# A change to a kernel

A Trainium2 kernel in raw Bass. Each change is traced through the code before it is run; then its result is given, and at the end why.

## The inputs

The reference program's inputs, by name, type and shape:

~~~text
x: float32 [16, 256, 256]
itok_B_0_6: int32 [16]
L0_cond_down_w: float32 [8, 256, 128]
L0_cond_down_b: float32 [8, 128]
L0_cond_up_w: float32 [8, 128, 256]
L0_cond_up_b: float32 [8, 256]
L0_cond_ln_g: float32 [8, 256]
L0_cond_ln_b: float32 [8, 256]
L0_ffn_gate_w: float32 [256, 8]
L0_ffn_gate_b: float32 [8]
L0_ffn_sh_w1: float32 [256, 1024]
L0_ffn_sh_b1: float32 [1024]
L0_ffn_sh_w2: float32 [1024, 256]
L0_ffn_sh_b2: float32 [256]
L0_ffn_ew1: float32 [8, 256, 1024]
L0_ffn_eb1: float32 [8, 1024]
L0_ffn_ew2: float32 [8, 1024, 256]
L0_ffn_eb2: float32 [8, 256]
~~~

## The kernel

This version passes the check below. Parts that the changes do not touch are left out, as marked.

~~~python
import itertools
from contextlib import ExitStack
import concourse.bass as bass
from concourse import mybir
F32 = mybir.dt.float32
F16 = mybir.dt.float16
I32 = mybir.dt.int32
U32 = mybir.dt.uint32
ALU = mybir.AluOpType
ACT = mybir.ActivationFunctionType
AX = mybir.AxisListType
B, S, D = 16, 256, 256
NE, I = 8, 1024
P = 128
NP = B // 2
TS = 256
NF = 2 * B * S // TS
NX = NF - 1 + NE
CAP = B * S + TS
ROWS = NE * CAP + TS
RH = 2 * D + 8
EXPMASK = 0x7F800000
TINY = 1e-30
NOWHERE = 1 << 20
NM = NE + 4
FIRST = -7
NS = 4 * NP
def base(p):
    return 7 * p // 2 + FIRST
def at(s, o):
    return [p for p in range(NP) if s - base(p) == o]
UNITS = [(NE, 0), (NE, 1)] + [(e, m) for e in range(NE) for m in range(2)]
NU = len(UNITS)
EARLY = 4
START = [-6, -2, 24, 27]
PACE = 8
def early(s, d):
    return [u for u in range(EARLY) if s == START[u] + d]
def late(n, c, d):
    return [u for u in range(EARLY, NU) if 4 * n + c - PACE * (u - EARLY) == d]
def adaln_moe(nc, x, xt, ids, wpack, vecs, gnb, gate_w, gate_b, w1, w2, b1, b2, out):
    ctx = ExitStack()
    with ctx:
        def sb(name, shape, dt):
            return ctx.enter_context(nc.sbuf_tensor(name, shape, dt))
        def sem(name):
            return ctx.enter_context(nc.semaphore(name))
        xs_d = nc.dram_tensor("xs_rows", (ROWS, RH // 2), I32, kind="Internal").ap()
        wreg = sb("wreg", [P, NE * 4096], F32)
        hf = sb("hf", [P, 4, 512], F32)
        hh = sb("hh", [P, 2, 4096], F16)
        hl = sb("hl", [P, 2, 4096], F16)
        stage = sb("stage", [P, 2, 2048], F32)
        xT16 = sb("xT16", [P, 3, 2048], F16)
        b2w = sb("b2w", [P, 2, 2, D], F32)
        b2t = sb("b2t", [P, 3, D], F32)
        b2s = sb("b2s", [P, D], F32)
        prm = sb("prm", [P, NE + 1, 16], F32)
        prme = sb("prme", [P, 3, 16], F32)
        ident = sb("ident", [P, P], F32)
        b1t = sb("b1t", [P, NE + 1, 8], F32)
        mxa = sb("mxa", [P, NM], F32)
        sm = sb("sm", [P, 20], F32)
        xgm = sb("xgm", [P, 6, 2, 4], F32)
        wsel = sb("wsel", [P, 4, 3, 2], F32)
        etab = sb("etab", [1, 4 * NX + NE], I32)
        we = wreg[:, :].bitcast(F16)
        weu = we.rearrange("p (e m h n) -> p e m h n", e=NE, m=2, h=2)
        wsh = weu[:, NE - 1, :, :, :]
        def carve(first, end, *sizes):
            ends = list(itertools.accumulate(sizes, initial=first))
            assert ends[-1] <= end, (ends[-1], end)
            return [wreg[:, a:a + n] for a, n in zip(ends, sizes)]
        SLOT = [4096 * i for i in range(NE + 1)]
        xT_, wpk_, zT_, st_, mv_, rs_, gnb_t, gw_, gwh_, gb, mxs, mxd, onesf, idt_, ones_, tri_, half = carve(
            SLOT[2], SLOT[3], 1536, 1540, 512, 24, 16, 48, 32, 16, 16, NE, NM, NM, P, B, 64, 64, 4)
        ups_, gbs_, Mp_, r_iota, base_, Lg_, MX_, EX_, ix_, MQ_, PQ_, pos_, rw_, mgs = carve(
            SLOT[3], SLOT[4], 768, 2048, 64, NE, 16, 64, 64, 64, 64, 128, 64, 24, 32, 4)
        yb_, k_iota, e_iota, j_iota, ltri_, t0_, t3_, zpad_, ge_ = carve(
            SLOT[4], 19408, 2048, NX, NE, 16, 64, 5 * NE, 2 * NX, RH, 128)
        xr_, acc_ = carve(19408, SLOT[7], 3120, 6144)
        tg_, = carve(SLOT[3] + 3500, SLOT[4], NX * NE)
        xT = xT_.rearrange("p (s n) -> p s n", s=3)
        wpk = wpk_[:, 0:1539].rearrange("p (s n) -> p s n", s=3)
        zT = zT_.rearrange("p (s n) -> p s n", s=2)
        st = st_.rearrange("p (i a) -> p i a", a=6)
        mv = mv_.rearrange("p (r i a) -> p r i a", r=2, a=2)
        rs = rs_.rearrange("p (r k i) -> p r k i", r=2, k=6)
        gw = gw_.rearrange("p (k e) -> p k e", k=2)
        gwh = gwh_.bitcast(F16).rearrange("p (k n) -> p k n", k=2)
        idt = idt_[0:1, :].bitcast(I32)
        ups = ups_.rearrange("p (s d) -> p s d", s=3)
        gbs = gbs_.rearrange("p (s q d) -> p s q d", s=4, q=2)
        yb = yb_.rearrange("p (r b n) -> p r b n", r=2, b=2)
        ones, tri = ones_.bitcast(F16), tri_.bitcast(F16)
        Mp = Mp_.bitcast(F16).rearrange("p (r k e) -> p r k e", r=2, e=NE)
        base16 = base_.bitcast(F16)[0:1, 0:32].rearrange("p (i e) -> p i e", e=NE)
        Lg, MX, EX = (a.rearrange("p (r i e) -> p r i e", r=2, e=NE) for a in (Lg_, MX_, EX_))
        ix8 = ix_.bitcast(U32).rearrange("p (r i e) -> p r i e", r=2, e=NE)
        MQ = MQ_.rearrange("p (r i q e) -> p r i q e", r=2, q=2, e=NE)
        PQ = PQ_.rearrange("p (i q e) -> p i q e", q=2, e=NE)
        pos = pos_.bitcast(I32).rearrange("p (r i q) -> p r i q", r=3, q=2)
        rw = rw_.rearrange("p (k i) -> p k i", i=4)
        xr = xr_.bitcast(F16).rearrange("p (r i n) -> p r i n", r=3, n=RH)
        acc = acc_.rearrange("p (r i d) -> p r i d", r=6, d=D)
        zpad = zpad_.bitcast(F16).rearrange("p (j n) -> p j n", j=2)
        ltri = ltri_[0:1, :].rearrange("p (a b) -> p a b", b=NE)
        t0 = t0_[0:1, :].rearrange("p (k e) -> p k e", e=NE)
        t3 = t3_[0:1, :].rearrange("p (k n) -> p k n", n=NX)
        ge = ge_[0:1, :].rearrange("p (a b) -> p a b", b=16)
        tg = tg_[0:1, :].rearrange("p (a b) -> p a b", b=NE)
        H = [ctx.enter_context(nc.psum_tensor(f"H{i}", [P, 512], F32)) for i in range(4)]
        Y = [ctx.enter_context(nc.psum_tensor(f"Y{i}", [P, 512], F32)) for i in range(2)]
        U = ctx.enter_context(nc.psum_tensor("U", [P, 512], F32))
        Z = ctx.enter_context(nc.psum_tensor("Z", [P, 512], F32))
        XS, XI, XM = sm[:, 0:1], sm[:, 1:2], sm[:, 2:3]
        HI_, TMP, WI, HB = sm[:, 3:4], sm[:, 4:5], sm[:, 5:6], sm[:, 6:7]
        XN, GM, TMP2 = sm[:, 7:8], sm[:, 8:9], sm[:, 9:10]
        small_max = sm[0:NM, 10:11]
        GS, GI, LS = sm[:, 11:12], sm[:, 14:15], sm[:, 15:16]
        M = H[3]
        LG = M[:, 0:64].rearrange("p (i n) -> p i n", i=4)
        RANK = M[:, 64:96].rearrange("p (i e) -> p i e", e=NE)
        COUNT = M[:, 96:104]
        def bound(u):
            return (M if u < 2 else U)[:, 0:P]
        def part(u):
            return sm[:, 16 + u % 2:17 + u % 2]
        def scale_of(u):
            return sm[:, 12 + u % 2:13 + u % 2]
        def unit_dst(u):
            ex, m = UNITS[u]
            return wsh[:, m, :, :] if ex == NE else weu[:, ex, m, :, :]
        def xT16_of(p):
            return xT16[:, p % 3, :].rearrange("p (a t) -> p a t", a=4)
        def xTe_of(n):
            return xT16[:, (0, 0, 2)[n % 3], (n % 3 == 1) * 1024:(n % 3 == 1) * 1024 + 1024].rearrange("p (a t) -> p a t", a=4)
        b2f = xT16[:, 1, 0:1024].bitcast(F32).rearrange("p (j d) -> p j d", j=2)
        hhw = hh[:, 1, 2048:3072].bitcast(F32).rearrange("p (j d) -> p j d", j=2)
        hlw = hl[:, 1, 2048:3072].bitcast(F32).rearrange("p (j d) -> p j d", j=2)
        def yo_of(n):
            return (hhw, hlw)[n % 2]
        def acc_of(b):
            return acc[:, b // 2 % 6, 2 * (b % 2):2 * (b % 2) + 2, :]
        def yb_of(b):
            return yb[:, b // 2 % 2, b % 2, :]
        def bc(ap, shape):
            return ap.broadcast_to(shape)
        d_small, d_ids, d_sc, d_add, d_pad = (sem("d_" + n) for n in ("small", "ids", "sc", "add", "pad"))
        d_b2s = sem("d_b2s")
        d_x = [sem(f"d_x{i}") for i in range(12)]
        d_xT, d_wp, d_up = ([sem(f"d_{n}{i}") for i in range(3)] for n in ("xT", "wp", "up"))
        d_gb = [sem(f"d_gb{i}") for i in range(4)]
        d_tr = [sem(f"d_tr{i}") for i in range(3)]
        d_row = [sem(f"d_row{i}") for i in range(3)]
        d_out = [sem(f"d_out{i}") for i in range(6)]
        d_st = [sem(f"d_st{i}") for i in range(2)]
        d_xe, d_b2 = ([sem(f"d_{n}{i}") for i in range(3)] for n in ("xe", "b2"))
        d_me = [sem(f"d_me{i}") for i in range(6)]
        p_mxr, p_mxb, p_sum, p_cnt = (sem("p_" + n) for n in ("mxr", "mxb", "sum", "cnt"))
        p_z, p_up, p_lg, p_rank, p_h, p_y = (sem("p_" + n) for n in ("z", "up", "lg", "rank", "h", "y"))
        pe_h, pe_y = sem("pe_h"), sem("pe_y")
        a_z, a_n, a_xh, a_ex, a_g, a_hh, a_sum, a_high = (sem("a_" + n) for n in ("z", "n", "xh", "ex", "g", "hh", "sum", "high"))
        ae_g, ae_prm, ae_b2 = sem("ae_g"), sem("ae_prm"), sem("ae_b2")
        v_own = sem("v_own")
        v_mxs, v_mxd, v_xs, v_gate, v_const, v_zpad = (sem("v_" + n) for n in ("mxs", "mxd", "xs", "gate", "const", "zpad"))
        v_y, v_rs, v_t, v_xl, v_L, v_M, v_sc, v_pos, v_meta = (sem("v_" + n) for n in ("y", "rs", "t", "xl", "L", "M", "sc", "pos", "meta"))
        v_lo, v_acc, v_scale, v_low, v_ptab, v_etab = (sem("v_" + n) for n in ("lo", "acc", "scale", "low", "ptab", "etab"))
        ve_lo, v_yo, v_sel = (sem("v_" + n) for n in ("elo", "yo", "sel"))
        q_set, q_ident, q_tri, q_iota = (sem("q_" + n) for n in ("set", "ident", "tri", "iota"))
        q_xb, q_xn, q_acc, q_tok, q_b2 = (sem("q_" + n) for n in ("xb", "xn", "acc", "tok", "b2"))
        q_root, v_var = sem("q_root"), sem("v_var")
        out_rows = out.rearrange("b s d -> (b s) d")
        def scattered(eng):
            for i in range(3):
                eng.wait_ge(d_row[i], 16 * 8 * len(range(i, NP, 3)))
        def stored(eng):
            for i in range(6):
                eng.wait_ge(d_out[i], 32 * len(range(i, NP, 6)))
        def stage_source(u):
            ex, m = UNITS[u]
            dst = stage[:, u % 2, :]
            if m == 0:
                return w1[ex].rearrange("(k p) n -> p k n", p=P), dst.rearrange("p (k n) -> p k n", k=2)
            return w2[ex].rearrange("(k p) n -> p k n", p=P), dst.rearrange("p (k n) -> p k n", k=8)
        def sync_program(sp):
            def load_x(b):
                if b >= 12:
                    sp.wait_ge(d_out[b // 2 % 6], 32)
                sp.dma_start(acc_of(b), x[b].rearrange("(j p) d -> p j d", p=P)).then_inc(d_x[b % 12], 16)
            def load_xT(b):
                if b >= 3:
                    sp.wait_ge(p_z, b - 2)
                sp.dma_start(xT[:, b % 3, :], xt[b].rearrange("p k n -> p (k n)")).then_inc(d_xT[b % 3], 16)
            def load_adapter(b):
                if b >= 3:
                    sp.wait_ge(p_up, b - 2)
                    sp.wait_ge(q_xb, b - 2)
                r = sp.value_load(idt[0:1, b:b + 1], min_val=0, max_val=NE - 1)
                sp.dma_start(wpk[:, b % 3, :], wpack[bass.ds(r, 1), :, :].rearrange("a p n -> p (a n)")).then_inc(d_wp[b % 3], 16)
                sp.dma_start(ups[:, b % 3, :], vecs[bass.ds(r, 1), 0:D].broadcast_to([P, D])).then_inc(d_up[b % 3], 16)
            def load_gb(b):
                if b >= 4:
                    sp.wait_ge(q_xn, b - 3)
                r = sp.value_load(idt[0:1, b:b + 1], min_val=0, max_val=NE - 1)
                sp.dma_start(gbs[:, b % 4, :, :].rearrange("p q d -> p (q d)"), vecs[bass.ds(r, 1), D:3 * D].broadcast_to([P, 2 * D])).then_inc(d_gb[b % 4], 16)
            def turn_rows(p):
                sp.wait_ge(v_xl, p + 1)
                if p >= 3:
                    sp.wait_ge(p_h, 8 * (p - 2))
                    sp.wait_ge(p_lg, p - 2)
                for i in range(4):
                    sp.dma_start_transpose(xT16_of(p)[:, :, i * P:(i + 1) * P], xr[:, p % 3, i, 0:2 * D]).then_inc(d_tr[p % 3], 16)
            def load_stage(u):
                if u >= 2:
                    sp.wait_ge(v_low, u - 1)
                src, dst = stage_source(u)
                sp.dma_start(dst, src).then_inc(d_st[u % 2], 16)
            def store_out(b):
                sp.wait_ge(v_acc, b + 1)
                sp.dma_start(out[b].rearrange("(j p) d -> p j d", p=P), acc_of(b)).then_inc(d_out[b // 2 % 6], 16)
            def pad(e):
                r = sp.value_load(etab[0:1, 4 * NX + e:4 * NX + e + 1], min_val=0, max_val=ROWS - TS)
                sp.dma_start(xs_d[bass.ds(r, TS), :].rearrange("(j p) n -> p j n", p=P), zpad[:, :, :].bitcast(I32)).then_inc(d_pad, 16)
            def load_rows(n):
                if n == 0:
                    scattered(sp)
                    sp.wait_ge(d_pad, 16 * (NE + 1))
                if n < 3:
                    sp.wait_ge(p_h, 8 * (NP - 1))
                    sp.wait_ge(p_lg, NP - 1)
                else:
                    sp.wait_ge(pe_h, 4 * (n - 2))
                r = sp.value_load(etab[0:1, NX + n:NX + n + 1], min_val=0, max_val=ROWS - TS)
                sp.dma_start_transpose(xTe_of(n), xs_d[bass.ds(r, TS), 0:D].bitcast(F16)).then_inc(d_xe[n % 3], 16)
                if n >= 6:
                    sp.wait_ge(d_add, 32 * (n - 5))
                sp.dma_start(xgm[:, n % 6, :, :], xs_d[bass.ds(r, TS), D:RH // 2].bitcast(F32).rearrange("(j p) d -> p j d", p=P)).then_inc(d_me[n % 6], 16)
                if n >= 3:
                    sp.wait_ge(q_b2, 3 * (n - 2))
                e = sp.value_load(etab[0:1, n:n + 1], min_val=0, max_val=NE - 1)
                sp.dma_start(b2t[:, n % 3, :], b2[bass.ds(e, 1), :].broadcast_to([P, D])).then_inc(d_b2[n % 3], 16)
            sp.dma_start(idt[:, :], ids.rearrange("(a b) -> a b", a=1)).then_inc(d_ids, 16)
            load_xT(0)
            sp.wait_ge(d_ids, 16)
            load_adapter(0)
            load_x(0)
            load_xT(1)
            load_adapter(1)
            load_x(1)
            load_gb(0)
            load_gb(1)
            load_xT(2)
            load_adapter(2)
            load_x(2)
            load_x(3)
            for s in range(FIRST, NS):
                for p in at(s, -2):
                    if p >= 2:
                        load_x(2 * p)
                        load_x(2 * p + 1)
                    for b in range(max(3, 2 * p), 2 * p + 2):
                        load_xT(b)
                        load_adapter(b)
                for p in at(s, -1):
                    if p:
                        load_gb(2 * p)
                        load_gb(2 * p + 1)
                for p in at(s, 6):
                    turn_rows(p)
                if s >= 6 and s % 2 == 0:
                    store_out((s - 6) // 2)
                for u in range(2, EARLY):
                    if s == START[u] - 1:
                        load_stage(u)
                if s == 0:
                    sp.wait_ge(v_zpad, 1)
                    sp.dma_start(xs_d[NE * CAP:ROWS, :].rearrange("(j p) n -> p j n", p=P), zpad[:, :, :].bitcast(I32)).then_inc(d_pad, 16)
                    sp.dma_start(b2s[:, :], b2[NE:NE + 1, :].broadcast_to([P, D])).then_inc(d_b2s, 16)
                if s == 26:
                    sp.wait_ge(v_ptab, 1)
                    for e in range(NE):
                        pad(e)
                if s == 27:
                    sp.wait_ge(v_etab, 1)
                if s == 30:
                    for n in range(2):
                        load_rows(n)
            load_stage(EARLY)
            for b in range(B - 3, B):
                store_out(b)
            for n in range(NX + 1):
                if n + 2 < NX:
                    load_rows(n + 2)
                for c in range(4):
                    for u in late(n, c, -8):
                        load_stage(u)
            sp.wait_ge(d_add, 32 * NX)
        def gpsimd_program(pool):
            pool.memset(ident[:, :], 0.0).then_inc(q_set, 1)
            pool.memset(ones[:, :], 1.0).then_inc(q_set, 1)
            pool.memset(onesf[:, :], 1.0).then_inc(q_set, 1)
            pool.memset(half[:, :], -0.5).then_inc(q_set, 1)
            pool.wait_ge(q_set, 4)
            pool.affine_select(out=ident[:, :], in_=ident[:, :], compare_op=ALU.not_equal, fill=1.0, base=0,
                               pattern=[[-1, P]], channel_multiplier=1).then_inc(q_ident, 1)
            pool.affine_select(out=tri[:, :], in_=ones[:, :], compare_op=ALU.is_gt, fill=0.0, base=0,
                               pattern=[[1, P]], channel_multiplier=-1).then_inc(q_tri, 1)
            pool.iota(t3_[:, 0:NX].bitcast(I32), pattern=[[1, NX]], base=0, channel_multiplier=0).then_inc(q_iota, 1)
            def xb(b):
                pool.wait_ge(d_up[b % 3], 16 * (b // 3 + 1))
                pool.wait_ge(d_x[b % 12], 16 * (b // 12 + 1))
                if b >= 4:
                    pool.wait_ge(v_xl, b // 2 - 1)
                    pool.wait_ge(q_acc, b - 3)
                    pool.wait_ge(a_xh, b // 2 - 1)
                pool.tensor_tensor(yb_of(b).rearrange("p (j d) -> p j d", j=2), acc_of(b),
                                   bc(ups[:, b % 3, :].unsqueeze(1), [P, 2, D]), ALU.add).then_inc(q_xb, 1)
            def root(p):
                pool.wait_ge(v_var, p + 1)
                pool.tensor_tensor(rs[:, p % 2, 1, :], rs[:, p % 2, 0, :], half[:, :], ALU.pow).then_inc(q_root, 1)
            def rows(b):
                pool.wait_ge(v_t, b + 1)
                y = yb_of(b).rearrange("p (j d) -> p j d", j=2)
                pool.tensor_tensor(y, y, bc(gbs[:, b % 4, 1:2, :], [P, 2, D]), ALU.add).then_inc(q_xn, 1)
            def residual(b):
                pool.wait_ge(q_xn, b + 1)
                pool.tensor_tensor(acc_of(b), acc_of(b), yb_of(b).rearrange("p (j d) -> p j d", j=2), ALU.add).then_inc(q_acc, 1)
            def tokens(p):
                if p >= 3:
                    pool.wait_ge(d_row[p % 3], 16 * 8 * (p // 3))
                pool.iota(xr[:, p % 3, :, 2 * D + 6:RH].bitcast(I32), pattern=[[P, 4], [0, 1]], base=512 * p, channel_multiplier=1).then_inc(q_tok, 1)
            def scatter(p, i):
                pool.wait_ge(v_pos, p + 1)
                pool.wait_ge(v_meta, p + 1)
                pool.wait_ge(v_xl, p + 1)
                pool.wait_ge(q_tok, p + 1)
                for q in range(2):
                    pool.indirect_dma_start(xs_d, bass.IndirectOffsetOnAxis(pos[:, p % 3, i, q:q + 1], 0), xr[:, p % 3, i, :].bitcast(I32), None).then_inc(d_row[p % 3], 16)
            for s in range(FIRST, NS):
                for p in at(s, 11):
                    scatter(p, 2)
                    scatter(p, 3)
                for p in at(s, 3):
                    root(p)
                for p in at(s, 5):
                    rows(2 * p)
                    rows(2 * p + 1)
                for p in at(s, 0):
                    xb(2 * p)
                for p in at(s, 1):
                    xb(2 * p + 1)
                for p in at(s, 6):
                    residual(2 * p)
                    residual(2 * p + 1)
                    tokens(p)
                for p in at(s, 10):
                    scatter(p, 0)
                    scatter(p, 1)
            def weigh_bias(n):
                pool.wait_ge(v_sel, n + 1)
                pool.wait_ge(d_b2[n % 3], 16 * (n // 3 + 1))
                if n >= 2:
                    pool.wait_ge(v_yo, n - 1)
                for j in range(2):
                    pool.tensor_scalar(b2w[:, n % 2, j, :], b2t[:, n % 3, :], wsel[:, n % 4, 0, j:j + 1], None, ALU.mult).then_inc(q_b2, 1)
                pool.wait_ge(q_b2, 3 * n + 2)
                pool.wait_ge(ae_b2, 2 * n + 2)
                pool.tensor_tensor(b2w[:, n % 2, :, :], b2w[:, n % 2, :, :], b2f[:, :, :], ALU.add).then_inc(q_b2, 1)
            def add_rows(n):
                pool.wait_ge(v_yo, n + 1)
                if n:
                    pool.wait_ge(d_add, 32 * n)
                for j in range(2):
                    pool.indirect_dma_start(out_rows, bass.IndirectOffsetOnAxis(xgm[:, n % 6, j, 3:4].bitcast(I32), 0), yo_of(n)[:, j, :],
                                            None, bounds_check=B * S - 1, oob_is_err=False, compute_op=ALU.add).then_inc(d_add, 16)
            weigh_bias(0)
            stored(pool)
            for n in range(1, NX):
                weigh_bias(n)
                add_rows(n - 1)
            add_rows(NX - 1)
        def scalar_program(act):
            def load_shared(m):
                src, dst = stage_source(m)
                act.dma_start(dst, src).then_inc(d_st[m], 16)
            for dst, src in ((gnb_t[:, :], gnb.rearrange("t e (a c) -> (t e a) c", c=32)),
                             (b1t[:, :, :], b1),
                             (gw[:, :, :], gate_w.rearrange("(k p) e -> p k e", p=P)),
                             (gb[:, :], gate_b.rearrange("(a e) -> a e", a=1).broadcast_to([P, NE]))):
                act.dma_start(dst, src, allow_slow_non_contiguous=True).then_inc(d_small, 16)
            load_shared(0)
            def relu(b):
                act.wait_ge(p_z, b + 1)
                if b >= 2:
                    act.wait_ge(p_up, b - 1)
                act.activation(zT[:, b % 2, :], Z[:, 0:256], ACT.Relu, bias=wpk[:, b % 3, 512:513]).then_inc(a_z, 1)
            def norm(p):
                act.wait_ge(v_rs, p + 1)
                r = rs[:, p % 2, :, :]
                for i in range(4):
                    y = yb[:, p % 2, i // 2, i % 2 * D:(i % 2 + 1) * D]
                    act.activation(y, y, ACT.Identity, bias=r[:, 5, i:i + 1], scale=r[:, 4, i:i + 1]).then_inc(a_n, 1)
            def high_rows(p):
                act.wait_ge(q_xn, 2 * p + 2)
                act.wait_ge(v_xs, 1)
                if p >= 3:
                    act.wait_ge(d_row[p % 3], 16 * 8 * (p // 3))
                    act.wait_ge(d_tr[p % 3], 16 * 4 * (p // 3))
                act.activation(xr[:, p % 3, :, 0:D], yb[:, p % 2, :, :].rearrange("p b (j d) -> p (b j) d", j=2), ACT.Copy, scale=XS).then_inc(a_xh, 1)
            def exps(p):
                act.wait_ge(v_sc, p + 1)
                act.activation(EX[:, p % 2, :, :], EX[:, p % 2, :, :], ACT.Exp).then_inc(a_ex, 1)
            def unit_out_free(u):
                ex, m = UNITS[u]
                if m == 0 and ex == 2:
                    act.wait_ge(v_xl, NP)
                    act.wait_ge(q_acc, B)
                    act.wait_ge(p_up, B)
                    act.wait_ge(v_etab, 1)
                    act.wait_ge(d_pad, 16 * (NE + 1))
                    scattered(act)
                if m == 0 and ex == 4:
                    stored(act)
                if m == 0 and ex == NE - 1:
                    act.wait_ge(p_y, B)
            def unit_sums(u):
                unit_out_free(u)
                act.wait_ge(d_st[u % 2], 16 * (u // 2 + 1))
                if u >= 2:
                    act.wait_ge(p_sum, u - 1)
                act.activation(unit_dst(u)[:, 0, :], stage[:, u % 2, :], ACT.Abs, accum_out=part(u)).then_inc(a_sum, 1)
            def unit_high(u):
                act.wait_ge(a_sum, u + 1)
                act.wait_ge(v_scale, u + 1)
                act.activation(unit_dst(u)[:, 0, :], stage[:, u % 2, :], ACT.Copy, scale=scale_of(u)).then_inc(a_high, 1)
            def gelu(t, c):
                g = 8 * t + c
                pr = prm[:, NE, :]
                act.wait_ge(p_h, g + 1)
                act.wait_ge(v_scale, 1)
                if g >= 4:
                    act.wait_ge(v_lo, (g - 4) // 2 + 1)
                act.activation(hf[:, g % 4, :], H[g % 3][:, :], ACT.Gelu_apprx_tanh, bias=pr[:, c:c + 1], scale=pr[:, 8:9]).then_inc(a_g, 1)
            def high_h(t, q):
                pr = prm[:, NE, :]
                g = 8 * t + 2 * q
                act.wait_ge(a_g, g + 2)
                if t >= 2:
                    act.wait_ge(p_y, 2 * (t - 1))
                act.activation(hh[:, t % 2, q * 1024:(q + 1) * 1024], hf[:, g % 4:g % 4 + 2, :].rearrange("p a n -> p (a n)"), ACT.Copy, scale=pr[:, 9:10]).then_inc(a_hh, 1)
            for s in range(FIRST, NS):
                t, q = s // 4, s % 4
                if s >= 0:
                    gelu(t, 2 * q)
                    gelu(t, 2 * q + 1)
                    high_h(t, q)
                for p in at(s, 0):
                    relu(2 * p)
                for p in at(s, 1):
# ... lines 461 to 490 left out
            def first_bias(n):
                act.wait_ge(v_sel, n + 1)
                if n:
                    act.wait_ge(q_b2, 3 * n)
                else:
                    act.wait_ge(d_b2s, 16)
                for j in range(2):
                    act.activation(b2f[:, j, :], b2s[:, :], ACT.Copy, scale=wsel[:, n % 4, 2, j:j + 1]).then_inc(ae_b2, 1)
# ... lines 499 to 508 left out
        def vector_program(dve):
            own = itertools.count(1)
            def pow2(src, inverse, scale, tmp=TMP):
                dve.tensor_scalar(tmp.bitcast(I32), src.bitcast(I32), EXPMASK, None, ALU.bitwise_and).then_inc(v_own, 1)
                dve.wait_ge(v_own, next(own))
                dve.tensor_scalar(inverse, tmp, TINY, 2.0 ** -14, ALU.max, ALU.mult).then_inc(v_own, 1)
                dve.wait_ge(v_own, next(own))
                return dve.reciprocal(scale, inverse)
# ... lines 517 to 550 left out
            def gate_halves():
                pow2(mxa[:, NE + 3:NE + 4], GI, GS, TMP2).then_inc(v_own, 1)
                dve.wait_ge(v_own, next(own))
                dve.tensor_scalar(LS, GI, XI, None, ALU.mult).then_inc(v_own, 1)
                next(own)
                dve.tensor_scalar(gwh[:, :, 0:NE], gw[:, :, :], GS, None, ALU.mult).then_inc(v_own, 1)
                dve.wait_ge(v_own, next(own))
                dve.scalar_tensor_tensor(gwh[:, :, NE:2 * NE], gw[:, :, :], GS, gwh[:, :, 0:NE], ALU.mult, ALU.subtract).then_inc(v_gate, 1)
            def constants():
                dve.tensor_scalar(base16[:, :, :], bc(k_iota[0:1, 0:NE].unsqueeze(1), [1, 4, NE]), float(CAP), None, ALU.mult).then_inc(v_own, 1)
                next(own)
                dve.tensor_scalar(e_iota[0:1, :], k_iota[0:1, 0:NE], float(CAP), None, ALU.mult).then_inc(v_own, 1)
                next(own)
                dve.tensor_scalar(j_iota[0:1, :], k_iota[0:1, 0:16], float(TS), None, ALU.mult).then_inc(v_own, 1)
                dve.wait_ge(v_own, next(own))
                dve.tensor_tensor(ltri, bc(k_iota[0:1, 0:NE].unsqueeze(2), [1, NE, NE]), bc(k_iota[0:1, 0:NE].unsqueeze(1), [1, NE, NE]),
                                  ALU.is_ge).then_inc(v_const, 1)
# ... lines 568 to 584 left out
            def unit_low(u):
                dve.wait_ge(a_high, u + 1)
                dve.scalar_tensor_tensor(unit_dst(u)[:, 1, :], stage[:, u % 2, :], scale_of(u), unit_dst(u)[:, 0, :],
                                         ALU.mult, ALU.subtract).then_inc(v_low, 1)
# ... lines 589 to 602 left out
            def variances(p, n):
                dve.wait_ge(v_own, n)
                dve.tensor_scalar(rs[:, p % 2, 0, :], mv[:, p % 2, :, 1], 1e-5, None, ALU.add).then_inc(v_var, 1)
            def roots(p):
                m, r = mv[:, p % 2, :, :], rs[:, p % 2, :, :]
                dve.wait_ge(q_root, p + 1)
                dve.scalar_tensor_tensor(r[:, 2, :], r[:, 1, :], -0.5, r[:, 0, :], ALU.mult, ALU.mult).then_inc(v_own, 1)
                dve.wait_ge(v_own, next(own))
                dve.tensor_tensor(r[:, 3, :], r[:, 2, :], r[:, 1, :], ALU.mult).then_inc(v_own, 1)
                dve.wait_ge(v_own, next(own))
                dve.scalar_tensor_tensor(r[:, 4, :], r[:, 3, :], 1.5, r[:, 1, :], ALU.add, ALU.mult).then_inc(v_own, 1)
                dve.wait_ge(v_own, next(own))
                dve.scalar_tensor_tensor(r[:, 5, :], m[:, :, 0], -1.0, r[:, 4, :], ALU.mult, ALU.mult).then_inc(v_rs, 1)
            def gain(b):
                dve.wait_ge(a_n, 2 * b + 2)
                dve.wait_ge(d_gb[b % 4], 16 * (b // 4 + 1))
                y = yb_of(b).rearrange("p (j d) -> p j d", j=2)
                dve.tensor_tensor(y, y, bc(gbs[:, b % 4, 0:1, :], [P, 2, D]), ALU.mult).then_inc(v_t, 1)
            def low_rows(p):
                dve.wait_ge(a_xh, p + 1)
                dve.scalar_tensor_tensor(xr[:, p % 3, :, D:2 * D], yb[:, p % 2, :, :].rearrange("p b (j d) -> p (b j) d", j=2), XS,
                                         xr[:, p % 3, :, 0:D], ALU.mult, ALU.subtract).then_inc(v_xl, 1)
            def choose(p):
                r = p % 2
                L = Lg[:, r, :, :]
# ... lines 628 to 652 left out
            def place(p):
                r = p % 2
                dve.wait_ge(p_rank, p + 1)
                dve.tensor_tensor(PQ, MQ[:, r, :, :, :], bc(RANK.unsqueeze(2), [P, 4, 2, NE]), ALU.mult).then_inc(v_own, 1)
                dve.wait_ge(v_own, next(own))
                if p >= 3:
                    dve.wait_ge(d_row[p % 3], 16 * 8 * (p // 3))
                with nc.allow_low_precision("positions"):
                    dve.reduce_sum(pos[:, p % 3, :, :], PQ, AX.X).then_inc(v_pos, 1)
# ... lines 662 to 721 left out
            def low_h(t, q):
                pr = prm[:, NE, :]
                g = 8 * t + 2 * q
                dve.wait_ge(a_hh, 4 * t + q + 1)
                if t >= 2:
                    dve.wait_ge(p_y, 2 * (t - 1))
                dve.scalar_tensor_tensor(hl[:, t % 2, q * 1024:(q + 1) * 1024], hf[:, g % 4:g % 4 + 2, :].rearrange("p a n -> p (a n)"), pr[:, 9:10],
                                         hh[:, t % 2, q * 1024:(q + 1) * 1024], ALU.mult, ALU.subtract).then_inc(v_lo, 1)
            def shared_rows(b):
                pr = prm[:, NE, :]
                dve.wait_ge(p_y, b + 1)
                dve.wait_ge(q_acc, b + 1)
                a = acc_of(b).rearrange("p j d -> p (j d)")
                dve.scalar_tensor_tensor(a, Y[b % 2][:, :], pr[:, 10:11], a, ALU.mult, ALU.add).then_inc(v_acc, 1)
# ... lines 736 to 740 left out
                    low_rows(p)
                for p in at(s, 4):
                    roots(p)
                for p in at(s, 5):
                    gain(2 * p)
                    gain(2 * p + 1)
                for p in at(s, 10):
                    place(p)
                    weigh(p)
                for p in at(s, 8):
                    choose(p)
                for p in at(s, 2):
                    statistics(2 * p)
                for p in at(s, 3):
                    variances(p, statistics(2 * p + 1))
                if s == 28:
                    tables()
                if s == -1:
                    gate_halves()
                    constants()
                for u in early(s, 4 if s < 4 else 3):
                    unit_low(u)
                for u in early(s, 2):
                    unit_scale(u)
                if s >= 0:
                    low_h(t, q)
            def split_h(n, c):
                pr = prme[:, n % 3, :]
                dst = slice(c * 512, (c + 1) * 512)
                if n >= 2:
                    dve.wait_ge(pe_y, n - 1)
                else:
                    dve.wait_ge(p_y, B - 2 + 2 * n)
                dve.wait_ge(ae_g, 8 * n + 2 * c + 2)
                dve.tensor_scalar(hh[:, n % 2, dst], hf[:, c, :], pr[:, 9:10], None, ALU.mult).then_inc(v_own, 1)
                dve.wait_ge(v_own, next(own))
                dve.scalar_tensor_tensor(hl[:, n % 2, dst], hf[:, c, :], pr[:, 9:10], hh[:, n % 2, dst],
                                         ALU.mult, ALU.subtract).then_inc(ve_lo, 1)
            def select(n):
                pr, w, m = prme[:, n % 3, :], wsel[:, n % 4, :, :], xgm[:, n % 6, :, :]
                dve.wait_ge(d_me[n % 6], 16 * (n // 6 + 1))
                dve.wait_ge(ae_prm, n + 1)
                if n >= 4:
                    dve.wait_ge(q_b2, 3 * (n - 3))
                    dve.wait_ge(v_yo, n - 3)
                dve.tensor_scalar(w[:, 2, :], m[:, :, 2], pr[:, 11:12], None, ALU.is_equal).then_inc(v_own, 1)
                next(own)
                dve.scalar_tensor_tensor(w[:, 0, :], m[:, :, 2], pr[:, 11:12], m[:, :, 0], ALU.is_equal, ALU.mult).then_inc(v_own, 1)
                dve.wait_ge(v_own, next(own))
                dve.tensor_tensor(w[:, 0, :], w[:, 0, :], m[:, :, 1], ALU.add).then_inc(v_sel, 1)
                dve.wait_ge(v_sel, n + 1)
                dve.tensor_scalar(w[:, 1, :], w[:, 0, :], pr[:, 10:11], None, ALU.mult).then_inc(v_own, 1)
                dve.wait_ge(v_own, next(own))
            def evacuate(n):
                dve.wait_ge(pe_y, n + 1)
                dve.wait_ge(q_b2, 3 * n + 3)
                if n >= 2:
                    dve.wait_ge(d_add, 32 * (n - 1))
                for j in range(2):
                    t = dve.scalar_tensor_tensor(yo_of(n)[:, j, :], Y[n % 2][:, j * D:(j + 1) * D], wsel[:, n % 4, 1, j:j + 1],
                                                 b2w[:, n % 2, j, :], ALU.mult, ALU.add)
                t.then_inc(v_yo, 1)
            for n in range(NX + 1):
                if n < NX:
                    for c in range(4):
                        split_h(n, c)
                        for u in late(n, c, 6):
                            unit_low(u)
                        for u in late(n, c, 4):
                            unit_scale(u)
                        if n == 0 and c == 0:
                            shared_rows(B - 3)
                        if n == 0 and c == 3:
                            shared_rows(B - 2)
                            shared_rows(B - 1)
                    select(n)
                if n >= 1:
                    evacuate(n - 1)
        def tensor_program(pe):
            pe.wait_ge(v_mxs, 1)
            pe.wait_ge(q_ident, 1)
            pe.matmul(U[0:NM, 0:P], mxs[:, :], ident[:, :], start=True, stop=True).then_inc(p_mxr, 1)
            pe.wait_ge(v_mxd, 1)
            pe.wait_ge(q_set, 4)
            pe.matmul(U[:, 128:128 + NM], onesf[0:NM, :], mxd[0:NM, :], start=True, stop=True).then_inc(p_mxb, 1)
            def unit_bound(u):
                pe.wait_ge(a_sum, u + 1)
                if u:
                    pe.wait_ge(v_scale, u)
                if u == 2:
                    pe.wait_ge(v_y, B)
                pe.matmul(bound(u), part(u).broadcast_to([P, P]), ident[:, :], start=True, stop=True).then_inc(p_sum, 1)
            def down(b):
                pe.wait_ge(d_wp[b % 3], 16 * (b // 3 + 1))
                pe.wait_ge(d_xT[b % 3], 16 * (b // 3 + 1))
                if b:
                    pe.wait_ge(a_z, b)
                for k in range(2):
                    t = pe.matmul(Z[:, 0:256], wpk[:, b % 3, k * P:(k + 1) * P], xT[:, b % 3, k * 256:(k + 1) * 256],
                                  start=k == 0, stop=k == 1)
                t.then_inc(p_z, 1)
            def up(b):
                pe.wait_ge(a_z, b + 1)
                if b:
                    pe.wait_ge(v_y, b)
                else:
                    pe.wait_ge(v_xs, 1)
                for j in range(2):
                    t = pe.matmul(U[:, j * D:(j + 1) * D], zT[:, b % 2, j * P:(j + 1) * P], wpk[:, b % 3, 256:512], start=True, stop=True)
                t.then_inc(p_up, 1)
            def logits(p):
                pe.wait_ge(d_tr[p % 3], 16 * 4 * (p // 3 + 1))
                pe.wait_ge(v_gate, 1)
                if p:
                    pe.wait_ge(v_pos, p)
                else:
                    pe.wait_ge(v_scale, 2)
                xp = xT16_of(p)
                for i in range(4):
                    for k in range(2):
                        pe.matmul(LG[:, i, :], xp[:, k, i * P:(i + 1) * P], gwh[:, k, 0:2 * NE], start=k == 0, stop=False, skip_group_check=True)
                    for k in range(2):
                        t = pe.matmul(LG[:, i, 0:NE], xp[:, 2 + k, i * P:(i + 1) * P], gwh[:, k, 0:NE], start=False, stop=k == 1, skip_group_check=True)
                t.then_inc(p_lg, 1)
            def rank(p):
                r = p % 2
                pe.wait_ge(v_M, p + 1)
                pe.wait_ge(v_const, 1)
                pe.wait_ge(v_L, p + 1)
                if p == 0:
                    pe.wait_ge(q_tri, 1)
                pe.matmul(RANK, ones[0:1, :], base16, start=True, stop=False)
                pe.matmul(RANK, tri[:, :], Mp[:, r, 3:7, :], start=False, stop=False)
                for k in range(3):
                    pe.matmul(RANK, ones[:, :], Mp[:, r, k:k + 4, :], start=False, stop=False)
                t = pe.matmul(RANK, ones[:, :], bc(Mp[:, r, 7:8, :], [P, 4, NE]), start=False, stop=True)
                t.then_inc(p_rank, 1)
            def total():
                pe.wait_ge(v_pos, NP)
                pe.matmul(COUNT, ones[:, :], Mp[:, NP % 2, 7, :], start=True, stop=True).then_inc(p_cnt, 1)
            def gemm1(t, c):
                g = 8 * t + c
                if c == 0:
                    pe.wait_ge(d_tr[t % 3], 16 * 4 * (t // 3 + 1))
                    if t == 0:
                        pe.wait_ge(v_low, 1)
                if g >= 3:
                    pe.wait_ge(a_g, g - 2)
                xp = xT16_of(t)
                for n, (k, h, a) in enumerate((k, h, a) for k in range(2) for h, a in ((0, 0), (0, 2), (1, 0))):
                    m = pe.matmul(H[g % 3][:, :], wsh[:, 0, h, k * 1024 + c * P:k * 1024 + c * P + P], xp[:, a + k, :], start=n == 0, stop=n == 5)
                m.then_inc(p_h, 1)
            def gemm2(t, j):
                pe.wait_ge(v_lo, 4 * t + 4)
                b = 2 * t + j // 2
                if j % 2 == 0 and b >= 2:
                    pe.wait_ge(v_acc, b - 1)
                if t == 0 and j == 0:
                    pe.wait_ge(v_low, 2)
                for c in range(8):
                    for n, (hx, h) in enumerate(((hh, 0), (hh, 1), (hl, 0))):
                        m = pe.matmul(Y[b % 2][:, j % 2 * D:(j % 2 + 1) * D], hx[:, t % 2, c * 512 + j * P:c * 512 + (j + 1) * P],
                                      wsh[:, 1, h, c * D:(c + 1) * D], start=c == 0 and n == 0, stop=c == 7 and n == 2)
                if j % 2:
                    m.then_inc(p_y, 1)
            for s in range(FIRST, NS):
                t, q = s // 4, s % 4
                if s >= 0:
                    gemm1(t, 2 * q)
                    gemm1(t, 2 * q + 1)
                for p in at(s, 9):
                    rank(p)
                for p in at(s, 7):
                    logits(p)
                for p in at(s, 1):
                    up(2 * p)
                    down(2 * p + 1)
                for p in at(s, 2):
                    up(2 * p + 1)
                for p in at(s, 0):
                    down(2 * p)
                for u in early(s, 1 if s < 4 else 2):
                    unit_bound(u)
                if s == 28:
                    total()
                if s >= 4:
                    gemm2(t - 1, q)
            def expert_gemm1(n, e):
                pe.wait_ge(d_xe[n % 3], 16 * (n // 3 + 1))
                xp = xTe_of(n)
                for c in range(4):
                    if n:
                        pe.wait_ge(ae_g, 8 * (n - 1) + 2 * c + 2)
                    else:
                        pe.wait_ge(a_g, 8 * NP)
                    for half in range(2):
                        col = (2 * c + half) * P
                        for i, (k, h, a) in enumerate((k, h, a) for k in range(2) for h, a in ((0, 0), (0, 2), (1, 0))):
                            m = pe.matmul(H[c][:, half * 256:(half + 1) * 256], we[:, bass.ds(e + h * 2048 + k * 1024 + col, P)],
                                          xp[:, a + k, :], start=i == 0, stop=i == 5)
                    m.then_inc(pe_h, 1)
                    for u in late(n, c, 3):
                        unit_bound(u)
            def expert_gemm2(n, e):
                pe.wait_ge(ve_lo, 4 * n + 4)
                if n >= 2:
                    pe.wait_ge(v_yo, n - 1)
                else:
                    pe.wait_ge(v_acc, B - 1 + n)
                for j in range(2):
                    for c in range(8):
                        for i, (hx, h) in enumerate(((hh, 0), (hh, 1), (hl, 0))):
                            m = pe.matmul(Y[n % 2][:, j * D:(j + 1) * D], hx[:, n % 2, c * 256 + j * P:c * 256 + (j + 1) * P],
                                          we[:, bass.ds(e + 4096 + h * 2048 + c * D, D)], start=c == 0 and i == 0, stop=c == 7 and i == 2)
                m.then_inc(pe_y, 1)
            pe.wait_ge(v_etab, 1)
            slot = None
            for n in range(NX + 1):
                before = slot
                if n < NX:
                    ready = pe.value_load(etab[0:1, 3 * NX + n:3 * NX + n + 1], min_val=4, max_val=2 * NE + 2)
                    slot = pe.value_load(etab[0:1, 2 * NX + n:2 * NX + n + 1], min_val=0, max_val=8192 * (NE - 1))
                    pe.wait_ge(v_low, ready)
                    expert_gemm1(n, slot)
                if n == 0:
                    for j in range(4):
                        gemm2(NP - 1, j)
                else:
                    expert_gemm2(n - 1, before)
        block = ctx.enter_context(nc.Block())
        block.sync(sync_program)
        block.gpsimd(gpsimd_program)
        block.scalar(scalar_program)
        block.vector(vector_program)
        block.tensor(tensor_program)
def kernel(**inputs):
    import numpy as np
    import concourse.bacc as bacc
    from concourse.bass_utils import run_bass_kernel_spmd
    g = {k: np.ascontiguousarray(v) for k, v in inputs.items()}
    wd, wu = g["L0_cond_down_w"], g["L0_cond_up_w"]
    lay = {
        "x": g["x"],
        "xt": g["x"].reshape(B, S, 2, P).transpose(0, 3, 2, 1),
        "ids": g["itok_B_0_6"],
        "wpack": np.concatenate([wd[:, 0:P, :], wd[:, P:2 * P, :], wu, g["L0_cond_down_b"][:, :, None]], axis=2),
        "vecs": np.concatenate([g["L0_cond_up_b"], g["L0_cond_ln_g"], g["L0_cond_ln_b"]], axis=1),
        "gnb": np.stack([g["L0_cond_ln_g"], g["L0_cond_ln_b"]]),
        "gate_w": g["L0_ffn_gate_w"],
        "gate_b": g["L0_ffn_gate_b"],
        "w1": np.concatenate([g["L0_ffn_ew1"], g["L0_ffn_sh_w1"][None]]),
        "w2": np.concatenate([g["L0_ffn_ew2"], g["L0_ffn_sh_w2"][None]]),
        "b1": np.concatenate([g["L0_ffn_eb1"], g["L0_ffn_sh_b1"][None]]).reshape(NE + 1, I // P, P).transpose(2, 0, 1),
        "b2": np.concatenate([g["L0_ffn_eb2"], g["L0_ffn_sh_b2"][None]]),
    }
    nc = bacc.Bacc("TRN2", target_bir_lowering=False, num_devices=1)
    arrays, args = {}, []
    for name, a in lay.items():
        arrays[f"in_{name}"] = np.ascontiguousarray(a)
        args.append(nc.dram_tensor(f"in_{name}", a.shape, mybir.dt.from_np(a.dtype), kind="ExternalInput").ap())
    args.append(nc.dram_tensor("out_y", (B, S, D), F32, kind="ExternalOutput").ap())
    adaln_moe(nc, *args)
    r = run_bass_kernel_spmd(nc, [arrays], core_ids=[0])
    return r.results[0]["out_y"]
~~~

## The check

Each version is built for the chip and then run in the instruction-level simulator with its race detector on. The run must end, and the outputs must be finite and agree with the reference within bounds. A version can fail by a data race, a semaphore race, a deadlock, NaN or inf, wrong values, a read of memory that it has not written, or a refusal by the build. The simulator fills memory that was never written with NaN and refuses most reads of bytes that still belong to an earlier tile. The race detector takes semaphore waits and drains, with what follows from them, as order. Queue order serves between TensorE's matmuls and transposes, except in the row-tile case below; on another engine it does not order a compute instruction's write after an earlier compute instruction's read, whatever the distance. It also counts as data races, when nothing orders them, two engines on one PSUM bank and 32-partition quadrant, reads included; two matmuls from different row tiles of one tiling mode into one bank and quadrant; and two Pool instructions in which different Q7 cores both read or both write the same 16 partitions, the cores being counted from each operand's start partition. A wait on an engine's compute instruction covers its earlier compute instructions. Most reads of SBUF or PSUM bytes last written under another tensor's name are refused, padding included.

## Change 1, to the kernel above

~~~diff
--- before.py
+++ after.py
@@ -33,7 +33,7 @@
 NU = len(UNITS)
 EARLY = 4
 START = [-6, -2, 24, 27]
-PACE = 8
+PACE = 6
 def early(s, d):
     return [u for u in range(EARLY) if s == START[u] + d]
 def late(n, c, d):
@@ -287,6 +287,7 @@
                     for n in range(2):
                         load_rows(n)
             load_stage(EARLY)
+            load_stage(EARLY + 1)
             for b in range(B - 3, B):
                 store_out(b)
             for n in range(NX + 1):
@@ -908,6 +909,8 @@
                 if s >= 0:
                     gemm1(t, 2 * q)
                     gemm1(t, 2 * q + 1)
+                if s >= 4:
+                    gemm2(t - 1, q)
                 for p in at(s, 9):
                     rank(p)
                 for p in at(s, 7):
@@ -923,8 +926,6 @@
                     unit_bound(u)
                 if s == 28:
                     total()
-                if s >= 4:
-                    gemm2(t - 1, q)
             def expert_gemm1(n, e):
                 pe.wait_ge(d_xe[n % 3], 16 * (n // 3 + 1))
                 xp = xTe_of(n)
~~~

### Trace

1. Hunks in order.
- `PACE = 8` becomes 6. `late()` then places units 4..17 (`NU` = 18) six steps apart, touching `stage`, `wreg`, `sm`, `prm`, bank U, `d_st`, `a_sum`, `p_sum`, `v_scale`, `a_high`, `v_low`.
- `load_stage(EARLY + 1)` is added on SP ahead of the last stores: `stage[:,1]`, `d_st[1]`, a wait on `v_low`.
- `gemm2(t - 1, q)` goes directly behind `gemm1` in the TensorE loop: banks Y, `hh`, `hl`, `wsh`, `p_y`.
- The old `gemm2` place at the step's end is removed; its waits travel with the call.

2. Is every unit loaded exactly once? In the loop `4n + c = 6(u-4) - 8`. Unit 4 gives -8 and unit 5 gives -2, both outside the loop; unit 6 gives 4 (n=1, c=0), unit 11 gives 34 (n=8, c=2), unit 17 gives 70 (n=17, c=2). The two explicit calls supply 4 and 5. With 8 unit 5 fell on step 0, so the extra call matches. The last `unit_low` is at step 84 (n=21), inside `NX` = 32-1+8 = 39.

3. Can SP hang at the new call? `sp.wait_ge(v_low, u - 1)` asks for 4, hence `unit_low(3)`, at DVE s = 27+3 = 30. That needs unit 3's stage, loaded at s=26, and its bound at PE s=29. Stores 13..15 and `load_rows(2)` now wait behind it, but `load_rows(0)` and `(1)` were issued at s=30. No printed wait before DVE's step 30 needs a later store. No cycle.

4. Is the loop load now early enough to block SP? Unit u waits for unit u-2's low, at step 6(u-4)-6, two steps after the load's own step. Unit 6: load at (1,0), wait met at (1,2). Unit 11: step 34, met at 36, tile 9. Unit 17: step 70, met at 72, tile 18. SP executes `load_rows(n + 2)` first, so tile 18's rows left at n=16. The wait needs only tile n+1, already loaded, so it ends.

5. Does the closer load overwrite a live stage? Unit u reuses unit u-2's half. `unit_low` waits `a_high`, itself after `a_sum`, and DVE's own read precedes `v_low`; `v_low >= u-1` covers all three readers. Each `d_st` parity has one load in flight.

6. Do units reach carved storage too soon? Unit 6 (expert 2) waits `v_xl`, `q_acc`, `p_up`, `v_etab`, `d_pad` and all scatters. Unit 10 (expert 4) waits `stored(act)`; its stores precede the SP loop. Unit 16 waits `p_y >= B` before the shared weights' slot is replaced. The guards are semaphores, not step distances.

7. Can scratch be reused too early? `unit_sums(u)` waits `p_sum >= u-1` for `part`; `unit_bound(u)` waits `v_scale >= u` before bank U is rewritten. On DVE, low(u) is at +6 and scale(u+1) at +10. The ACT placement of late units, `unit_scale` and `tables` are left out. For e from 1, expert e's second unit, u=2e+3, is now low at step 12e rather than 16e-2, so `pe.wait_ge(v_low, ready)` is met at an earlier step.

8. Can the moved `gemm2` deadlock? At s=4, `gemm2(0,0)` needs `v_lo` 4, DVE s=3, and `v_low` 2, unit 1 at s=2. At s=16, `gemm2(3,0)` needs `v_lo` 16, DVE s=15. At s=28, `gemm2(6,0)` needs `v_lo` 28, DVE s=27. That DVE work uses rank at offset 9 for place at 10, and up at 1 and 2 for statistics at 2 and 3: earlier PE steps. ACT reaches `high_h` at step start, so its relu dependency is on the preceding step's down.

9. Two of the same-step users of PE results: `unit_scale(2)` at DVE s=26 needs `unit_bound(2)` at PE s=26, now behind `gemm2(5,2)`. That needs `v_lo` 24 (s=23) and `v_acc` 10. The store schedule gives row 9 at s=24; the `shared_rows` call itself is in left-out lines. `tables()` at s=28 needs `total()`, behind `gemm2(6,0)`, which needs step 27 and `v_acc` 11. Neither asks for step 28's DVE work.

10. Does `p_y` lose cover? It no longer covers the same step's logits, rank, up and down. Its consumers guard `hh`, `hl` and Y; `xT16` reuse waits `p_h` and `p_lg` itself. `p_y >= B` comes from the unmoved final `gemm2`.

11. Are PSUM groups disturbed? `gemm2` finishes each column half before the next start in that Y bank. The Trainium skill says `first_mm` clears bits only in the written bank and quadrants, so M, U and Z groups are untouched. `v_acc >= b-1` orders Y reuse against DVE.

12. No fault was found. The riskiest access is the earlier stage load, closed by `sp.wait_ge(v_low, u - 1)`; the moved matmul keeps its own waits. The forecast is a pass, with left-out ACT placement the residual risk.

Verdict before the run: it passes the check (chance of passing: 88 in 100).

### Result

The version passed the check.

## Why change 1 passed

A near version deadlocked:

~~~text
DeadlockException: Deadlock detected!
simulate(): machine quiescent with 7 timeline(s) still parked — deadlock:
  Core 0: SP waits for PL, PL waits for DVE, DVE waits for ACT, ACT waits for SP.
  Core 0: SP is stuck at I-1084 (TensorLoad, kernel.py:241): q_b2 (Sem213) is 3 and must be >= 6. PL I-2935 (TensorScalarPtr, kernel.py:366) would add 1, but comes 1 instruction after I-2934, where PL is stuck; 113 more instructions would add to it.
[cut]
~~~

From that version to this one:

~~~diff
--- before.py
+++ after.py
@@ -288,4 +288,5 @@
                         load_rows(n)
             load_stage(EARLY)
+            load_stage(EARLY + 1)
             for b in range(B - 3, B):
                 store_out(b)
~~~

The deciding rule is in the code: each unit must be loaded once, and `late()` yields nothing for a negative step. Under `PACE = 6` a load runs where `4 * n + c` equals 6(u-4)-8: -8 for unit 4, -2 for unit 5, 4 for unit 6. Since `4 * n + c` starts at 0, units 4 and 5 need explicit calls; under 8, unit 5 fell on step 0.

`load_stage(EARLY + 1)` supplies unit 5, and its wait `v_low >= 4` is met by `unit_low(3)`.

The near version differs only by lacking that line. Units 1 and 3 leave `d_st[1]` at 32, while `unit_sums(5)` waits for 48. Likely ACT stops there; the message gives only "ACT waits for SP", and ACT's late placement is left out. The rest of the ring fits: DVE waits for ACT, likely in `split_h` on `ae_g`, so `select(1)` is never reached. Pool then cannot pass `weigh_bias(1)`, and `q_b2` stays at 3. SP sits in `load_rows(4)`, which asks for 3*(4-2) = 6, as printed. The next odd load, unit 7 at step 10, lies behind that call on SP.

The `gemm2` move is in both versions; the passing run shows no deadlock or race from it.

On a chip. No chip run of this version is shown, and a pass in the simulator leaves that open.

The trace in hindsight. Step 2 decided it: unit 5 at -2 lies outside the loop and the explicit call matches. Step 3 showed that the call's wait ends. Recounted: unit 17 loads at 70, its low comes at 84 = 4*21, `NX` is 39; `gemm2(5, 2)` at s=26 needs `v_lo` 24 and `v_acc` 10. Steps 7, 9 and 12 rested partly on left-out lines (ACT's late placement, `unit_scale`, `tables`, the `shared_rows` call); the pass settles those doubts for this run in the simulator. Step 12 named the stage overwrite as riskiest, while the near run shows the missing load was the edge, which step 2 had already closed.

To carry over. When the pace of a software schedule is shortened, recompute which items fall before the loop's first step, and check that each has an explicit load in the prologue whose wait can be met there.
